# A change to a kernel

A Trainium2 kernel in raw Bass. Each change is traced through the code before it is run; then its result is given, and at the end why.

## The inputs

From the reference program:

~~~python
kernel_name = 'mk_macaron_d1_jaxref_r8_98bd3e'
~~~

The reference program's inputs, by name, type and shape:

~~~text
L0_attn_hidden_states: float32 [2, 1024, 512]
L0_attn_w_qkv: float32 [768, 512]
L0_attn_b_qkv: float32 [768]
L0_attn_w_dense: float32 [512, 512]
L0_attn_b_dense: float32 [512]
L0_ffn_w1: float32 [1792, 512]
L0_ffn_mean_w1: float32 [1792, 512]
L0_ffn_w2: float32 [512, 1792]
L0_ffn_mean_w2: float32 [512, 1792]
L0_ffn_w3: float32 [1792, 512]
L0_ffn_mean_w3: float32 [1792, 512]
~~~

## The kernel

This version passes the check below. Parts that the changes do not touch are left out, as marked.

~~~python
import numpy as np
import concourse.bass as bass
from concourse import mybir
F32 = mybir.dt.float32
F16 = mybir.dt.float16
BF16 = mybir.dt.bfloat16
I32 = mybir.dt.int32
I8 = mybir.dt.int8
ALU = mybir.AluOpType
ACT = mybir.ActivationFunctionType
AX = mybir.AxisListType
P = 128
BATCH, SEQ, HID, INTER = 2, 1024, 512, 1792
HEAD, KV_HEADS, Q_PER_KV = 16, 8, 4
TOKEN_TILES = BATCH * SEQ // P
SEQ_TILES = SEQ // P
HB = HID // P
# ... lines 18 to 25 left out
QKV = ROT + KC
ROWS = 3 * HEAD
MROWS = ROWS + 2
# ... lines 29 to 35 left out
BUF = 4
# ... lines 37 to 71 left out
WIDE_TURNS = [
# ... lines 73 to 80 left out
SINGLE_TURNS = [
# ... lines 82 to 90 left out
TURN = turns(SINGLE_TURNS, [])
WIDE = turns(WIDE_TURNS, [("qk", 0, o) for o in range(3)])
# ... lines 93 to 96 left out
def build(nc, x_in, w1t, m1t, w3t, m3t, w2t, m2t, wqkvt, b_qkv, wdt, b_d, cos_in, sin_in, out):
    from contextlib import ExitStack
    RADD, RMAX = bass.bass_isa.ReduceOp.add, bass.bass_isa.ReduceOp.max
# ... lines 100 to 103 left out
    W_T = HB * INTER * 2
# ... lines 105 to 109 left out
    w1s, w3s, w2s = halves(w_all, 0, HB), halves(w_all, 2 * W_T, HB), halves(w_all, 4 * W_T, IT)
# ... lines 111 to 115 left out
    WB = HB * INTER * 4
    BASE_AT = (B0 + 4096 + WB, B0 + 4096, X0 + TPC * HID * 4)
    wbase = [at(f"wbase{i}", [P, HB * INTER], F32, a) for i, a in enumerate(BASE_AT)]
    wsign = at("wsign", [P, HB * INTER], I8, B0 + 4096 + 2 * WB)
    assert BASE_AT[2] + WB == BASE_AT[1] and B0 + 4096 + 2 * WB + HB * INTER <= D0
    first_h = at("first_h", [P, HB, INTER], F32, BASE_AT[0])
    first_hs = at("first_hs", [P, HB, 2 * INTER], F16, BASE_AT[1])
    w_raw = at("w_raw", [P, 3, HB * INTER], F32, A0)
# ... lines 124 to 131 left out
    xt0 = [at("xt0_hi", [P, HB, CHUNK], F16, D0), at("xt0_lo", [P, HB, CHUNK], F16, D0 + 4096)]
    xt1 = [at("xt1_hi", [P, HB, CHUNK], F16, C0), at("xt1_lo", [P, HB, CHUNK], F16, C0 + 4096)]
# ... lines 134 to 138 left out
    cos = at("cos", [P, SEQ_TILES, HEAD], F32, K0 + 1024)
    sin = at("sin", [P, SEQ_TILES, HEAD], F32, K0 + 1536)
# ... lines 141 to 146 left out
    part = at("part", [P, 4, 2], F32, K0 + 2368)
    allr = at("allr", [P, 4, 2], F32, K0 + 2400)
    wc = at("wc", [P, 5, 6], F32, K0 + 3008)
    scal = at("scal", [P, 8], F32, K0 + 2528)
    rec = at("rec", [P, 4, Q_PER_KV], F32, K0 + 2560)
    rowmaxes = [at(f"rowmax{i}", [P, SEQ_TILES + SEQ_TILES // 2, 2, 2], F32, K0 + a) for i, a in enumerate((2624, 3712))]
    nm = at("nm", [P, 2, 2, 2, SEQ_TILES], F16, K0 + 2816)
# ... lines 154 to 157 left out
    wq = [at("wq_hi", [P, HB, QKV], F16, B0), at("wq_lo", [P, HB, QKV], F16, B0 + 6144)]
    wq_raw = at("wq_raw", [P, HB * QKV], F32, B0 + 12288)
    xt5 = [at("xt5_hi", [P, HB, CHUNK], F16, B0 + 12288), at("xt5_lo", [P, HB, CHUNK], F16, B0 + 16384)]
    xt6 = [at("xt6_hi", [P, HB, CHUNK], F16, B0 + 24576), at("xt6_lo", [P, HB, CHUNK], F16, B0 + 28672)]
# ... lines 162 to 170 left out
    vs = [at(f"vs{i}", [P, SEQ_TILES, 32], F32, W0 + 8192 + i * 1024) for i in range(BUF)]
# ... lines 172 to 174 left out
    context = at("context", [P, SEQ_TILES, KV_HEADS // 2, BATCH, 2 * QW], F32, 0)
# ... lines 176 to 178 left out
    mrow = at("mrow", [8 * SEQ_TILES, P], F16, B0 + 34816)
    probs = [at(f"probs{i}", [P, Q_PER_KV, 512], F32, B0 + i * 8192) for i in range(PBUF)]
    ctx_sb = at("ctx_sb", [P, 512], F32, B0 + 32768)
    wd_raw = at("wd_raw", [P, HB, HID], F32, R0)
    wd_at = [at(f"wd_at{i}", [P, 2, HID], F16, a) for i, a in enumerate((D0 + 6144, D0 + 14336, B0 + 30720, C0 + 6144))]
    wd = [at(f"wd_{n}", [P, HB, HID], F16, R0 + 4096 * i) for i, n in enumerate(("hi", "lo"))]
    bd = at("bd", [P, HID], F32, R0 + 8192)
    ctx_t = [[at(f"ctx_t{n}{i}", [P, HB, P], F16, R0 + 10240 + i * 2048 + j * 1024) for j, n in enumerate(("hi", "lo"))]
# ... lines 187 to 190 left out
    w1b, w3b, w2b = halves(w1b_all, 0, HB), halves(w32b_all, 0, HB), halves(w32b_all, 2 * W_T, IT)
    assert 57344 + 2 * W_T == X0
    ffn2 = working("b", 8192)
    xt1b = [at("xt1b_hi", [P, HB, CHUNK], F16, 0), at("xt1b_lo", [P, HB, CHUNK], F16, 4096)]
    ps = ctx.enter_context(nc.psum_tensor("ps", [P, 8, 512], F32))
    GATE, UP, DOWN, LNT = 0, 1, 2, 6
    PAIR_BANK, SINGLE_BANK, CTX_BANK = 4, 6, 7
    spill = nc.dram_tensor("spill", [P, 6 * W_T // 2], F16)
    def sem(name):
        return ctx.enter_context(nc.semaphore(name))
# ... lines 201 to 210 left out
    part_ready = sem("part_ready")
    allr_ready = sem("allr_ready")
# ... lines 213 to 230 left out
    pair_taken, single_taken, wide_taken = sem("pair_taken"), sem("single_taken"), sem("wide_taken")
# ... lines 232 to 235 left out
    dt_full, ctx_hi_ready, ctx_lo_ready, dense_full, bias_ready, x2_ready = (
        sem("dt_full"), sem("ctx_hi_ready"), sem("ctx_lo_ready"), sem("dense_full"), sem("bias_ready"), sem("x2_ready"))
# ... lines 238 to 245 left out
    def slice_of(w, t, p):
        if w < 2:
            return t.rearrange("p (a b) -> p a b", a=HB)[:, :, 2 * P * p:2 * P * (p + 1)]
        return t.rearrange("p (a b) -> p a b", a=IT)[:, 2 * p:2 * p + 2, :]
    def half(w, j, p):
        return slice_of(w, WEIGHTS[w][0][j].rearrange("p a b -> p (a b)"), p)
    def x_tiles_ready(eng, n):
        if n < 4:
            eng.wait_ge(x_loaded[n], 16)
        elif n < 8:
            eng.wait_ge(resid_ready, TPC * (n - 4) + TPC)
        else:
            eng.wait_ge(x2_ready, TPC * (n - 8) + TPC)
    def xt_of(n):
        return {5: xt5, 6: xt6, 7: xt1}.get(n) or (xt0 if n % 2 == 0 else (xt1b if n >= 8 else xt1))
    LN_AT = {4: 4, 8: 5, 12: 6}
    def taken(use):
        return TURN[use] + 1
# ... lines 264 to 272 stand in the diff
    def _(sp):
        x_rows = x_in.rearrange("(n p) h -> p n h", p=P)
        out_rows = out.rearrange("(n p) h -> p n h", p=P)
        def load_x(c):
            sp.dma_start(x[:, TPC * c:TPC * (c + 1), :], x_rows[:, TPC * c:TPC * (c + 1), :]).then_inc(x_loaded[c], 16)
        load_x(0)
        sources = [(w1t, m1t), (w3t, m3t), (w2t, m2t)]
        def load_piece(w, p, which):
            _, slot, first, n, cols = WEIGHTS[w]
            src = sources[w][which].rearrange("(t p) n -> p t n", p=P)
            per = cols // src.shape[2]
            to = w_raw[:, w, p * cols:(p + 1) * cols] if which == 0 else wbase[slot][:, p * cols:(p + 1) * cols]
            sp.dma_start(to.rearrange("p (t n) -> p t n", t=per), src[:, per * p:per * (p + 1), :])\
                .then_inc((w_loaded if which == 0 else m_loaded)[first + p], 16)
# ... lines 287 to 298 left out
        sp.dma_start(spill.ap(), w_all[:, :]).then_inc(spilled, 16)
        sp.wait_ge(down_full, IT)
        sp.dma_start(wq_raw[:, :].rearrange("p (t n) -> p t n", t=HB), wqkvt.rearrange("(t p) n -> p t n", p=P))\
            .then_inc(wq_loaded, 16)
        sp.dma_start(bq[:, :], b_qkv.partition_broadcast(P)).then_inc(tables_loaded, 16)
        sp.wait_ge(qklo_ready, 2 * TOKEN_TILES)
        sp.wait_ge(v_ready, TOKEN_TILES)
        sp.dma_start(wd_raw[:, :, :], wdt.rearrange("(t p) n -> p t n", p=P)).then_inc(wd_loaded, 16)
        sp.dma_start(bd[:, :], b_d.partition_broadcast(P)).then_inc(wd_loaded, 16)
        for g in range(GROUPS):
            sp.wait_ge(wide_taken, drained(("rowmax", g, 0)))
            for n in range(4):
                i, b = divmod(n, 2)
                at_row = 64 * b + ROWS + i
# ... lines 313 to 319 stand in the diff
                        sp.dma_start(wd[i][:, 2 * n:2 * n + 2, :], wd_at[2 * i + n][:, :, :]).then_inc(wd_placed, 16)
        sp.wait_ge(spilled, 16)
        sp.wait_ge(wide_taken, drained(("qk", GROUPS - 1, 2)))
        sp.dma_start(w1b_all[:, :], spill.ap()[:, 0:W_T]).then_inc(w1_back, 16)
        sp.wait_ge(pv_full, NU * GROUPS)
        sp.wait_ge(single_taken, len(TURN))
        sp.dma_start(w32b_all[:, :], spill.ap()[:, W_T:3 * W_T]).then_inc(w32_back, 16)
        for c in range(CHUNKS):
            sp.wait_ge(resid_ready, TOKEN_TILES + TPC * (c + 1))
            sp.dma_start(out_rows[:, TPC * c:TPC * (c + 1), :], x[:, TPC * c:TPC * (c + 1), :]).then_inc(out_stored, 16)
        sp.wait_ge(out_stored, 16 * CHUNKS)
    @block.gpsimd
    def _(pool):
# ... lines 333 to 361 left out
        def over_partitions(w):
            pool.wait_ge(part_ready, w + 1)
            nc.gpsimd.partition_all_reduce(allr[:, w, 0:1], part[:, w, 0:1], P, RADD).then_inc(allr_ready, 1)
            nc.gpsimd.partition_all_reduce(allr[:, w, 1:2], part[:, w, 1:2], P, RMAX).then_inc(allr_ready, 1)
# ... lines 366 to 377 left out
        for i in range(TOKEN_TILES):
# ... lines 379 to 382 left out
            for lo in (0, H2):
                table = sin[:, i % SEQ_TILES, lo:lo + H2].unsqueeze(1).to_broadcast([P, ROT // HEAD, H2])
# ... lines 385 to 393 left out
        def copy_v(g):
            if g >= GROUPS:
                return
            b, kv = divmod(g, KV_HEADS)
            if g == 0:
                pool.wait_ge(ones_ready, 2 * BUF)
            pool.wait_ge(v_ready, SEQ_TILES * (b + 1))
            if g >= BUF:
                pool.wait_ge(pv_full, NU * (g - BUF + 1))
            nc.gpsimd.tensor_copy(vs[g % BUF][:, :, 0:HEAD], v_all[:, SEQ_TILES * b:SEQ_TILES * (b + 1), kv, :])\
                .then_inc(vs_ready, 1)
        def mask_unit(g, u):
            if not 0 <= g < GROUPS:
                return
            pool.wait_ge(wide_taken, drained(("scores", g, (u, 1))))
# ... lines 409 to 437 stand in the diff
            mask_unit(k - 1, 6)
    @block.scalar
    def _(act):
        dump = ps[:, DOWN:DOWN + 4, :].rearrange("p a b -> p (a b)")
        score_unit = act.alloc_register("score_unit")
        def magnitude(w, p):
            _, slot, first, n, cols = WEIGHTS[w]
            if w < 2:
                act.wait_ge(diff_ready, first + p + 1)
            else:
                act.wait_ge(diff2_ready, p + 1)
            if first + p:
                act.wait_ge(abs_ready, first + p)
# ... lines 451 to 463 left out
        def ln_hi(n, j):
            act.wait_ge(lnt_full, TPC * n + j + 1)
            nc.scalar.copy(xt_of(n)[0][:, :, j * P:(j + 1) * P],
                           ps[:, LNT + j % 2, :].rearrange("p (a b) -> p a b", a=HB)).then_inc(xhi_ready, 1)
        def first_silu(t):
# ... lines 469 to 472 left out
            nc.scalar.activation(first_tile(t), ps[:, FIRST_BANKS[t % 4], :].rearrange("p (a b) -> p a b", a=2),
                                 ACT.Silu, scale=scal[:, 0:1]).then_inc(silu_ready, 1)
# ... lines 475 to 478 left out
        for p in range(4):
            magnitude(0, p)
            sign(0, p)
            if p == 0:
                for j in range(TPC):
                    ln_hi(0, j)
# ... lines 485 to 521 left out
        for j in range(TPC):
            ln_hi(1, j)
        def silu(T, u, bufs):
# ... lines 525 to 527 left out
            nc.scalar.activation(bufs["silu"][u][:, :], ps[:, GATE, :], ACT.Silu, scale=scal[:, 0:1])\
# ... lines 529 to 534 left out
        def ffn(f, bufs):
            for c in range(1 - f, CHUNKS):
# ... lines 537 to 545 left out
                if (f, c) == (0, CHUNKS - 1):
                    for t in range(2, IT):
                        if t in LN_AT:
                            ln_hi(LN_AT[t], 0)
                            ln_hi(LN_AT[t], 1)
                        silu(T0 + t, t % 2, bufs)
                        if t in LN_AT:
                            ln_hi(LN_AT[t], 2)
                            ln_hi(LN_AT[t], 3)
# ... lines 555 to 561 left out
                for t in (IT - 2, IT - 1):
                    if t == IT - 2 and ln is not None:
                        ln_hi(ln, 0)
                        ln_hi(ln, 1)
                    silu(T0 + t, t % 2, bufs)
                    if t == IT - 2 and ln is not None:
                        ln_hi(ln, 2)
                        ln_hi(ln, 3)
                    h_hi(T0 + t, t % 2, bufs)
        ffn(0, ffn1)
        def take_qk(g, o):
# ... lines 573 to 576 left out
            nc.scalar.copy(dst, wide(("qk", g, o))[:, 0, :].bitcast(F16)).then_inc(wide_taken, 1)
# ... lines 578 to 585 left out
        def take_raw(i):
# ... lines 587 to 592 left out
            nc.scalar.activation(qkv_raw[i % 2][:, :].rearrange("p (s n) -> p s n", s=2), ps[:, b0:b0 + 2, 0:QKV // 2],
                                 ACT.Copy, scale=scal[:, 3:4]).then_inc(raw_ready, 1)
        act.wait_ge(spilled, 16)
        for i in range(TOKEN_TILES):
            if i in (6, 7):
                ln_hi(7, 2 * (i - 6))
                ln_hi(7, 2 * (i - 6) + 1)
# ... lines 600 to 608 left out
        def exps(g, u, pair):
# ... lines 610 to 616 left out
            nc.scalar.activation(probs[u % PBUF][:, 2 * pair:2 * pair + 2, 0:q1 - q0],
                                 wide(("scores", g, (u, pair)))[:, :, 0:q1 - q0], ACT.Exp, scale=score_unit)\
                .then_inc(wide_taken, 1)
        def take_rowmax(g):
# ... lines 621 to 625 left out
            nc.scalar.copy(mrow[:, :], wide(("rowmax", g, 0))[0:8 * SEQ_TILES, 0, :].bitcast(F16)[:, 0:P]).then_inc(wide_taken, 1)
        def take_context(g, c):
# ... lines 628 to 632 left out
            nc.scalar.copy(ctx_sb[:, :], ps[:, CTX_BANK, :]).then_inc(ctx_ready, 1)
# ... lines 634 to 656 left out
            exps(k - 1, 3, 0)
            exps(k - 1, 3, 1)
            exps(k - 1, 4, 0)
            exps(k - 1, 4, 1)
            exps(k - 1, 5, 0)
            take_context(k - 1, 0)
            exps(k - 1, 5, 1)
            exps(k - 1, 6, 0)
            exps(k - 1, 6, 1)
        def context_high(i):
            act.wait_ge(dt_full, i + 1)
            act.wait_ge(dense_full, i - 1)
            nc.scalar.copy(ctx_t[i % 2][0][:, :, :].rearrange("p a b -> p (a b)"), ps[:, rows_bank(i), :])\
# ... lines 670 to 678 stand in the diff
        steps = [0]
        def chain(ins):
            steps[0] += 1
            ins.then_inc(dve_chain, 1)
            dve.wait_ge(dve_chain, steps[0])
        def norm_stats(n):
            m = n % 4
            x_tiles_ready(dve, n)
            for j in range(TPC):
                nc.vector.bn_stats(out=stats[:, j, :], in_=x[:, TPC * m + j, :]).then_inc(dve_chain, 1)
            steps[0] += TPC
            dve.wait_ge(dve_chain, steps[0])
            for j in range(TPC):
                nc.vector.bn_aggr(out=mean_var[:, m, j, :], in_=stats[:, j, :]).then_inc(dve_chain, 1)
            steps[0] += TPC
            dve.wait_ge(dve_chain, steps[0])
            var, y, a, b = (nw[:, i, :] for i in range(4))
            chain(nc.vector.tensor_scalar(var, mean_var[:, m, :, 1], EPS, None, ALU.add))
            chain(nc.vector.tensor_scalar(a.bitcast(I32), var.bitcast(I32), 1, None, ALU.logical_shift_right))
            chain(nc.vector.tensor_scalar(y.bitcast(I32), a.bitcast(I32), -1, RSQRT_SEED, ALU.mult, ALU.add))
            for _ in range(3):
                chain(nc.vector.tensor_tensor(out=a, in0=y, in1=y, op=ALU.mult))
                chain(nc.vector.tensor_tensor(out=b, in0=a, in1=var, op=ALU.mult))
                chain(nc.vector.tensor_scalar(a, b, -0.5, 1.5, ALU.mult, ALU.add))
                chain(nc.vector.tensor_tensor(out=y, in0=y, in1=a, op=ALU.mult))
            chain(nc.vector.tensor_scalar(rstd[:, m, :], y, XS, None, ALU.mult))
        def normalised(n):
            m = n % 4
            if n:
                dve.wait_ge(lnt_full, TPC * n)
            for j in range(TPC):
                nc.vector.tensor_scalar(xnorm[j][:, :], x[:, TPC * m + j, :], mean_var[:, m, j, 0:1],
                                        rstd[:, m, j:j + 1], ALU.subtract, ALU.mult).then_inc(xnorm_ready, 1)
        def layer_norm(n):
            norm_stats(n)
            normalised(n)
        def ln_lo(n, j):
            dve.wait_ge(xhi_ready, TPC * n + j + 1)
            nc.vector.tensor_tensor(out=xt_of(n)[1][:, :, j * P:(j + 1) * P],
                                    in0=ps[:, LNT + j % 2, :].rearrange("p (a b) -> p a b", a=HB),
                                    in1=xt_of(n)[0][:, :, j * P:(j + 1) * P], op=ALU.subtract).then_inc(xlo_ready, 1)
        def base_max(w, p):
            _, slot, first, n, cols = WEIGHTS[w]
            dve.wait_ge(m_loaded[first + p], 16)
            nc.vector.tensor_reduce(bmax[:, first + p:first + p + 1], wbase[slot][:, p * cols:(p + 1) * cols],
                                    AX.X, ALU.max, apply_absolute_value=True).then_inc(bmax_ready, 1)
# ... lines 725 to 740 left out
        def weight_parts(w):
# ... lines 742 to 744 left out
            nc.vector.tensor_reduce(part[:, w, 0:1], dabs[:, first:first + n], AX.X, ALU.add)
            nc.vector.tensor_reduce(part[:, w, 1:2], bmax[:, first:first + n], AX.X, ALU.max).then_inc(part_ready, 1)
        def weight_stats(w):
            dve.wait_ge(allr_ready, 2 * (w + 1))
            chain(nc.vector.tensor_scalar(wc[:, w, 0:1], allr[:, w, 0:1], 1.0 / (INTER * HID), None, ALU.mult))
            chain(nc.vector.tensor_tensor(out=wc[:, w, 1:2], in0=wc[:, w, 0:1], in1=allr[:, w, 1:2], op=ALU.add))
# ... lines 751 to 764 left out
        def first_product(t):
# ... lines 766 to 768 left out
            nc.vector.scalar_tensor_tensor(out=tile, in0=ps[:, FIRST_BANKS[t % 4], :].rearrange("p (a b) -> p a b", a=2),
                                           scalar=scal[:, 1:2], in1=tile, op0=ALU.mult, op1=ALU.mult).then_inc(h_ready, 1)
# ... lines 771 to 776 left out
        layer_norm(0)
# ... lines 778 to 780 left out
        for j in range(TPC):
            ln_lo(0, j)
# ... lines 783 to 789 left out
        chain(nc.vector.tensor_scalar(scal[:, 0:1], wc[:, 0, 4:5], 1.0 / XS, None, ALU.mult))
        chain(nc.vector.tensor_scalar(scal[:, 1:2], wc[:, 0, 3:4], 1.0 / (XS * H_BOUND), None, ALU.mult))
# ... lines 792 to 823 left out
        chain(nc.vector.tensor_scalar(scal[:, 4:5], wc[:, 0, 4:5], 0.5 * H_BOUND, wc[:, 1, 4:5], ALU.mult, ALU.mult))
        chain(nc.vector.tensor_tensor(out=scal[:, 2:3], in0=scal[:, 4:5], in1=wc[:, 2, 4:5], op=ALU.mult))
# ... lines 826 to 833 left out
        layer_norm(1)
        for j in range(TPC):
            ln_lo(1, j)
        def product(T, u, bufs):
# ... lines 838 to 842 left out
            nc.vector.scalar_tensor_tensor(out=bufs["h"][u][:, :], in0=ps[:, UP, :], scalar=scal[:, 1:2],
# ... lines 844 to 849 left out
        def residual(f, c):
            dve.wait_ge(down_full, f * CHUNKS * IT + (c + 1) * IT)
            if f == 1:
                dve.wait_ge(x2_ready, TPC * (c + 1))
            for j in range(TPC):
                xi = x[:, TPC * c + j, :]
                nc.vector.scalar_tensor_tensor(out=xi, in0=ps[:, DOWN + j, :], scalar=scal[:, 2:3], in1=xi,
                                               op0=ALU.mult, op1=ALU.add).then_inc(resid_ready, 1)
        def ffn(f, bufs):
            for c in range(1 - f, CHUNKS):
# ... lines 860 to 866 left out
                if (f, c) == (0, CHUNKS - 1):
                    for t in range(2, IT):
                        if t + 2 in LN_AT:
                            norm_stats(LN_AT[t + 2])
                        if t + 1 in LN_AT:
                            normalised(LN_AT[t + 1])
                        if t in LN_AT:
                            for j in range(TPC):
                                ln_lo(LN_AT[t], j)
# ... lines 876 to 878 left out
                if ln is not None:
                    layer_norm(ln)
# ... lines 881 to 885 left out
                if f == 0 and c == 1:
                    dve.wait_ge(wq_loaded, 16)
                    nc.vector.tensor_reduce(part[:, 3, 1:2], wq_raw[:, :], AX.X, ALU.max, apply_absolute_value=True)
                    nc.vector.memset(part[:, 3, 0:1], 0.0).then_inc(part_ready, 1)
                    dve.wait_ge(allr_ready, 8)
                    dve.wait_ge(tables_loaded, 48)
                    chain(nc.vector.tensor_reduce(bqmax[:, :], bq[:, :], AX.X, ALU.max, apply_absolute_value=True))
                    chain(nc.vector.tensor_scalar(wc[:, 3, 1:2], bqmax[:, :], 1.0 / 64, allr[:, 3, 1:2], ALU.mult, ALU.max))
                    power_of_two(3)
                    chain(nc.vector.tensor_scalar(scal[:, 3:4], wc[:, 3, 4:5], 1.0 / XS, None, ALU.mult))
                    assert steps[0] == WQ_READY, steps[0]
                    chain(nc.vector.tensor_scalar(scal[:, 5:6], wc[:, 3, 3:4], XS / M_UNIT, None, ALU.mult))
                    chain(nc.vector.tensor_scalar(wc[:, 4, 0:1], allr[:, 3, 1:2], float(HID), bqmax[:, :], ALU.mult,
# ... lines 899 to 906 left out
                if f == 0 and c == 2:
# ... lines 908 to 913 left out
                    nc.vector.tensor_scalar(brow[:, :], bq[0:64, :], scal[0:64, 5:6], None, ALU.mult).then_inc(brow_ready, 1)
                    nc.vector.memset(row_ones[:, :], M_UNIT / 32).then_inc(brow_ready, 1)
                    dve.wait_ge(brow_ready, 2)
                    nc.vector.scalar_tensor_tensor(out=brow[32:64, :], in0=bq[32:64, :], scalar=scal[32:64, 5:6],
                                                   in1=brow[32:64, :], op0=ALU.mult, op1=ALU.subtract).then_inc(brow_ready, 1)
                for t in (IT - 2, IT - 1):
                    if t == IT - 2 and ln is not None:
                        for j in range(TPC):
                            ln_lo(ln, j)
# ... lines 923 to 926 left out
        def along(i):
# ... lines 928 to 930 left out
            factor = cos[:, i % SEQ_TILES, :].unsqueeze(1).to_broadcast([P, ROT // HEAD, HEAD])
# ... lines 932 to 947 left out
        for i in range(TOKEN_TILES + 1):
            if i in (6, 7):
                ln_lo(7, 2 * (i - 6))
                ln_lo(7, 2 * (i - 6) + 1)
# ... lines 952 to 957 left out
            if i == 2:
                norm_stats(7)
            if i == 4:
                normalised(7)
        def reduce_piece(k, r):
# ... lines 963 to 968 left out
            if kind == "pair":
# ... lines 970 to 972 left out
                src = ps[:, PAIR_BANK:PAIR_BANK + 2, 0:w * len(parts)]
                if len(parts) == 1:
                    dst = rowmax[:, slot, :, j]
                elif len(parts) == 2:
# ... lines 977 to 984 left out
            nc.vector.tensor_reduce(rowmax[:, slot, kind, j:j + 1], ps[:, SINGLE_BANK, 0:w], AX.X, ALU.max)\
                .then_inc(single_taken, 1)
        def split_rowmax(k):
# ... lines 988 to 990 left out
            dve.wait_ge(single_taken, taken(("piece", k, max(r for r in range(NP_) if r not in PAIR_PIECES))))
            half = SEQ_TILES // 2
# ... lines 993 to 998 left out
            top = rowmax[:, 0:SEQ_TILES, :, :].rearrange("p t b j -> p (b j) t")
# ... lines 1000 to 1003 left out
                                           op1=ALU.subtract).then_inc(nm_ready, 1)
        def normalise(g, c):
            if not 0 <= g < GROUPS:
                return
            b, kv = divmod(g, KV_HEADS)
            dve.wait_ge(ctxt_full, g * 2 + c + 1)
            if c or g:
                dve.wait_ge(single_taken, taken(("ctx", g, 0) if c else ("ctx", g - 1, 1)))
            t = ps[:, SINGLE_BANK, :].rearrange("p (t h d) -> p t h d", t=4, h=Q_PER_KV)
            nc.vector.reciprocal(rec[:, :, :], t[:, :, :, HEAD]).then_inc(rec_ready, 1)
            dve.wait_ge(rec_ready, g * 2 + c + 1)
            at_col = QW * (kv % 2)
            dst = context[:, 4 * c:4 * c + 4, kv // 2, b, at_col:at_col + QW].rearrange("p t (h d) -> p t h d", d=HEAD)
# ... lines 1017 to 1027 stand in the diff
            power_of_two(3)
            chain(nc.vector.tensor_tensor(out=scal[:, 4:5], in0=wc[:, 3, 4:5], in1=wc[:, 4, 4:5], op=ALU.mult))
            nc.vector.tensor_copy(wc[:, 3, 1:2], allr[:, 3, 1:2]).then_inc(wd_scaled, 1)
        for k in range(GROUPS):
            reduce_piece(k, 0)
            reduce_piece(k, 1)
            reduce_piece(k, 2)
            reduce_piece(k, 3)
            reduce_piece(k, 4)
            reduce_piece(k, 5)
            reduce_piece(k, 6)
            reduce_piece(k, 7)
            reduce_piece(k, 8)
            reduce_piece(k, 9)
            reduce_piece(k, 10)
            reduce_piece(k, 11)
            reduce_piece(k, 12)
            normalise(k - 2, 0)
            reduce_piece(k, 13)
            reduce_piece(k, 14)
            reduce_piece(k, 15)
            reduce_piece(k, 16)
            reduce_piece(k, 17)
            reduce_piece(k, 18)
            reduce_piece(k, 19)
            reduce_piece(k, 20)
            reduce_piece(k, 21)
            normalise(k - 2, 1)
            reduce_piece(k, 22)
# ... lines 1057 to 1065 stand in the diff
        def context_high(i):
            dve.wait_ge(dt_full, i + 1)
            if i >= 2:
                dve.wait_ge(dense_full, i - 1)
            nc.vector.tensor_copy(ctx_t[i % 2][0][:, :, :].rearrange("p a b -> p (a b)"), ps[:, rows_bank(i), :])\
                .then_inc(ctx_hi_ready, 1)
        def context_low(i):
            dve.wait_ge(ctx_hi_ready, i + 1)
            hi, lo = (t[:, :, :].rearrange("p a b -> p (a b)") for t in ctx_t[i % 2])
            nc.vector.tensor_tensor(out=lo, in0=ps[:, rows_bank(i), :], in1=hi, op=ALU.subtract).then_inc(ctx_lo_ready, 1)
# ... lines 1076 to 1082 stand in the diff
        bias_x(0)
        bias_x(1)
        context_high(1)
        context_low(1)
        bias_x(2)
        bias_x(3)
        add_dense(0)
        context_high(2)
        context_low(2)
# ... lines 1092 to 1102 stand in the diff
        bias_x(8)
        bias_x(9)
        add_dense(3)
        normalise(14, 1)
        context_high(5)
# ... lines 1108 to 1120 stand in the diff
        bias_x(15)
        add_dense(6)
        normalise(15, 1)
        add_dense(7)
        context_low(SEQ_TILES)
        for i in range(SEQ_TILES, TOKEN_TILES):
# ... lines 1127 to 1137 stand in the diff
        mm, tr = nc.tensor.matmul, nc.tensor.transpose
        PASSES = ((0, 0), (0, 1), (1, 0))
        def ln_transpose(n, j):
            q = TPC * n + j
            pe.wait_ge(xnorm_ready, q + 1)
            if q >= 2:
                pe.wait_ge(xlo_ready, q - 1)
            for h in range(HB):
                last = tr(ps[:, LNT + j % 2, h * P:(h + 1) * P], xnorm[j][:, h * P:(h + 1) * P], ident[:, :])
            last.then_inc(lnt_full, 1)
        def up_product(bank, w, xt, t, full):
            for k in range(HB):
                for n, (a, b) in enumerate(PASSES):
                    last = mm(ps[:, bank, :], w[a][:, k, bass.ts(t, P)], xt[b][:, k, :],
                              start=(k == 0 and n == 0), stop=(k == HB - 1 and n == 2))
            last.then_inc(full, 1)
# ... lines 1154 to 1161 left out
        def down(T, t, u, w, bufs, first, last_tile):
# ... lines 1163 to 1165 left out
            for j in range(TPC):
                for n, (a, b) in enumerate(PASSES):
                    last = mm(ps[:, DOWN + j, :], hs[a][:, j * P:(j + 1) * P], w[b][:, t, :],
                              start=(first and n == 0), stop=(last_tile and n == 2))
            last.then_inc(down_full, 1)
        def first_chunk():
# ... lines 1172 to 1186 left out
            for t in range(IT):
# ... lines 1188 to 1190 left out
                for j in range(TPC):
                    for n, (a, b) in enumerate(PASSES):
                        last = mm(ps[:, DOWN + j, :], first_split(t, a)[:, j * P:(j + 1) * P], w2s[b][:, t, :],
                                  start=(t == 0 and n == 0), stop=(t == IT - 1 and n == 2))
                last.then_inc(down_full, 1)
                if t == IT - 3:
                    ln_transpose(1, 0)
                    ln_transpose(1, 1)
            ln_transpose(1, 2)
            ln_transpose(1, 3)
        def ffn(f, bufs, wa, wb, wc_):
            for c in range(1 - f, CHUNKS):
# ... lines 1203 to 1208 left out
                for t in range(2):
# ... lines 1210 to 1215 left out
                    elif c > 1 - f:
                        down(T0 - 1, IT - 1, 1, wc_, bufs, False, True)
                if (f, c) == (0, CHUNKS - 1):
                    for t in range(2, IT):
                        if t in LN_AT:
                            ln_transpose(LN_AT[t], 0)
                            ln_transpose(LN_AT[t], 1)
                        gate(T0 + t, t, wa, xt)
                        if t in LN_AT:
                            ln_transpose(LN_AT[t], 2)
                            ln_transpose(LN_AT[t], 3)
# ... lines 1227 to 1235 left out
                for t in (IT - 2, IT - 1):
                    if t == IT - 2 and ln is not None:
                        ln_transpose(ln, 0)
                        ln_transpose(ln, 1)
                    gate(T0 + t, t, wa, xt)
                    if t == IT - 2 and ln is not None:
                        ln_transpose(ln, 2)
                        ln_transpose(ln, 3)
# ... lines 1244 to 1247 left out
        for j in range(TPC):
            ln_transpose(0, j)
        first_chunk()
        ffn(0, ffn1, w1s, w3s, w2s)
        def single_free(use):
            if TURN[use]:
                pe.wait_ge(single_taken, TURN[use])
        def wide_free(use):
            if WIDE[use] > 1:
                pe.wait_ge(wide_taken, WIDE[use] - 1)
        def transpose_qk(g, o):
# ... lines 1259 to 1261 left out
            if o == 0:
                pe.wait_ge(qkhi_ready, 2 * SEQ_TILES * (b + 1))
                pe.wait_ge(qklo_ready, 2 * SEQ_TILES * (b + 1))
# ... lines 1265 to 1267 left out
            for tt in range(SEQ_TILES):
                if o < 2:
                    h = Q_PER_KV * kv + 2 * o
                    src = parts_q[:, SEQ_TILES * b + tt, h:h + 2, :].rearrange("p h c -> p (h c)")
                    last = tr(bank[:, tt * P:(tt + 1) * P], src, ident16[:, :])
                else:
                    for at_row in (0, 64):
                        last = tr(bank[at_row:at_row + 64, tt * P:(tt + 1) * P], parts_k[:, SEQ_TILES * b + tt, kv, :],
                                  ident16[:, :])
            last.then_inc(qkt_full, 1)
        def qkv(i):
# ... lines 1279 to 1293 left out
            for s in range(2):
                mm(ps[:, 2 * (i % 2) + s, 0:QKV // 2], row_ones[:, :], brow[:, s * QKV // 2:(s + 1) * QKV // 2],
                   start=True, stop=False)
                for k in range(HB):
                    for n, (a, b) in enumerate(PASSES):
                        last = mm(ps[:, 2 * (i % 2) + s, 0:QKV // 2], xt[a][:, k, j * P:(j + 1) * P],
                                  wq[b][:, k, s * QKV // 2:(s + 1) * QKV // 2], start=False,
                                  stop=(k == HB - 1 and n == 2))
            last.then_inc(qkv_full, 1)
        for i in range(TOKEN_TILES):
            if i in (6, 7):
                ln_transpose(7, 2 * (i - 6))
                ln_transpose(7, 2 * (i - 6) + 1)
            qkv(i)
        def partial(bank, off, b, v, qt, j, k0, w):
            return mm(ps[:, bank, off:off + w], qa[v][64 * b:64 * b + ROWS, j, qt * P:(qt + 1) * P],
                      ka[v][64 * b:64 * b + ROWS, k0:k0 + w], start=True, stop=k0 + w < P * (qt + 1))
        def lower(bank, off, b):
            return mm(ps[:, bank, off:off + P], shifted[64 * b:64 * b + 64, 64:192], negmask[64 * b:64 * b + 64, :],
                      start=False, stop=False)
        def upper(bank, off, b):
            return mm(ps[:, bank, off + 64:off + P], shifted[64 * b:64 * b + 64, 0:128],
                      negmask[64 * b:64 * b + 64, 0:64], start=False, stop=True)
        def score_piece(k, r):
# ... lines 1318 to 1321 left out
            if r == 0:
                pe.wait_ge(wide_taken, drained(("qk", k, 2)))
            if kind == "pair":
# ... lines 1325 to 1328 left out
                for qt, slot, j, k0, w in parts:
                    for b in (0, 1):
                        last = partial(PAIR_BANK + b, off, b, v, qt, j, k0, w)
                    off += w
                    if k0 + w == P * (qt + 1):
                        for b in (0, 1):
                            lower(PAIR_BANK + b, off - P, b)
                        for b in (0, 1):
                            last = upper(PAIR_BANK + b, off - P, b)
                last.then_inc(pair_full, 1)
# ... lines 1339 to 1341 left out
            for qt, slot, j, k0, w in parts:
                last = partial(SINGLE_BANK, off, kind, v, qt, j, k0, w)
                if k0 + w == P * (qt + 1):
                    lower(SINGLE_BANK, off + w - P, kind)
                    last = upper(SINGLE_BANK, off + w - P, kind)
                off += w
            last.then_inc(single_full, 1)
        def transpose_rowmax(g):
# ... lines 1350 to 1353 left out
            bank = wide(("rowmax", g, 0))[0:8 * SEQ_TILES, 0, :].bitcast(F16)
            tr(bank[:, 0:P], nm[:, :, :, :, :].rearrange("p i b j t -> p (i b j t)"), ident16[:, :])\
                .then_inc(mt_full, 1)
        def scores_t(g, u, pair):
            if not 0 <= g < GROUPS:
                return
            q0, q1, _ = unit_cols(u)
            kt = UNITS[u][1]
            v = g % BUF
            if u == 0 and pair == 0:
                pe.wait_ge(m_placed, 64 * g + 64)
            wide_free(("scores", g, (u, pair)))
            bank = wide(("scores", g, (u, pair)))
            for b in (0, 1):
                last = mm(bank[:, b, 0:q1 - q0], ka[v][64 * b:64 * b + MROWS, kt * P:(kt + 1) * P],
                          qa[v][64 * b:64 * b + MROWS, pair, q0:q1], start=True, stop=True)
            last.then_inc(st_full, 1)
        def values(g, u):
# ... lines 1372 to 1375 left out
            pe.wait_ge(wide_taken, drained(("scores", g, (u, 1))))
# ... lines 1377 to 1383 left out
            for h in range(Q_PER_KV):
                last = mm(ps[32 * h:32 * h + 32, CTX_BANK, at:512], vs[g % BUF][:, kt, :],
                          probs[u % PBUF][:, h, 0:q1 - q0], start=first, stop=u in (3, NU - 1))
            last.then_inc(pv_full, 1)
        def transpose_context(g, c):
# ... lines 1389 to 1392 left out
            for j in range(4):
                last = tr(ps[:, SINGLE_BANK, j * P:(j + 1) * P], ctx_sb[:, j * P:(j + 1) * P], ident[:, :])
            last.then_inc(ctxt_full, 1)
# ... lines 1396 to 1456 left out
            score_piece(k, 21)
            values(k - 1, 3)
            transpose_context(k - 2, 1)
            scores_t(k - 1, 5, 1)
            score_piece(k, 22)
            scores_t(k - 1, 6, 0)
            score_piece(k, 23)
            values(k - 1, 4)
            score_piece(k, 24)
            scores_t(k - 1, 6, 1)
        def transpose_rows(i):
            b, tt = divmod(i, SEQ_TILES)
            if tt % 4 == 0:
# ... lines 1470 to 1481 stand in the diff
        def project(i, q):
            if i == 0 and q == 0:
                pe.wait_ge(wd_placed, 64)
# ... lines 1485 to 1577 stand in the diff
        values(15, 7)
        scores_t(15, 10, 0)
        project(6, 0)
        values(15, 8)
        scores_t(15, 10, 1)
        project(6, 1)
        values(15, 9)
        scores_t(15, 11, 0)
        transpose_rows(7)
        scores_t(15, 11, 1)
# ... lines 1588 to 1607 stand in the diff
        pe.wait_ge(w1_back, 16)
        pe.wait_ge(w32_back, 16)
        ffn(1, ffn2, w1b, w3b, w2b)
    ctx.close()
SLICES = IT // 2
LN_STEPS = 4 + 4 + 3 + 12 + 1
WEIGHT_STEPS = 2 + 6
SCAL_READY = LN_STEPS + WEIGHT_STEPS + 2
WQ_READY = SCAL_READY + 2 * WEIGHT_STEPS + 2 + 2 * LN_STEPS + 2 + 6 + 1
def rotation_tables():
    inv = (1.0 / np.float32(1000000.0) ** (np.arange(0, HEAD, 2, dtype=np.float32) / np.float32(HEAD))).astype(np.float32)
    f = np.outer(np.arange(SEQ, dtype=np.float32), inv).astype(np.float32)
    c, s = np.cos(f).astype(np.float32), np.sin(f).astype(np.float32)
# ... lines 1621 to 1644 left out
~~~

## The check

Each version is built for the chip and then run in the instruction-level simulator with its race detector on. The run must end, and the outputs must be finite and agree with the reference within bounds. A version can fail by a data race, a semaphore race, a deadlock, NaN or inf, wrong values, a read of memory that it has not written, or a refusal by the build. The simulator fills memory that was never written with NaN and refuses most reads of bytes that still belong to an earlier tile.

## Change 1, to the kernel above

~~~diff
--- before.py
+++ after.py
@@ -264,9 +264,7 @@
     def drained(use):
         return WIDE[use] + 1
     def rows_bank(i):
-        return PAIR_BANK if i < SEQ_TILES else PAIR_BANK + i % 2
-    def dense_bank(i):
-        return PAIR_BANK + 1 if i < SEQ_TILES else i % 2
+        return PAIR_BANK + i % 2
     def wide(use):
         return ps[:, 2 * (WIDE[use] % 2):2 * (WIDE[use] % 2) + 2, :]
     @block.sync
@@ -313,7 +311,7 @@
                 sp.dma_start(qa[g % BUF][at_row:at_row + 1, :, :].rearrange("r j (t q) -> r (j t) q", q=P),
                              mrow[2 * SEQ_TILES * n:2 * SEQ_TILES * (n + 1), :])\
                     .then_inc(m_placed, 16)
-            if g == 4:
+            if g == 7:
                 sp.wait_ge(wdlo_ready, HB)
                 for i in range(2):
                     for n in range(2):
@@ -409,29 +407,36 @@
             p = probs[u % PBUF][:, :, 0:P]
             nc.gpsimd.affine_select(out=p, in_=p, compare_op=ALU.is_ge, fill=0.0, base=0,
                                     pattern=[[0, Q_PER_KV], [1, P]], channel_multiplier=-1).then_inc(diag_ready, 1)
-        def dense_high(n):
+        def dense_scaled(n):
             if n == 0:
                 pool.wait_ge(wd_scaled, 1)
             chain(nc.gpsimd.tensor_scalar(wd_raw[:, n, :], wd_raw[:, n, :], wc[:, 3, 3:4], None, ALU.mult))
+        def dense_high(n):
             nc.gpsimd.tensor_copy(wd_at[n // 2][:, n % 2, :], wd_raw[:, n, :]).then_inc(wdhi_ready, 1)
         def dense_low(n):
             pool.wait_ge(wdhi_ready, n + 1)
             nc.gpsimd.tensor_tensor(out=wd_at[2 + n // 2][:, n % 2, :], in0=wd_raw[:, n, :], in1=wd_at[n // 2][:, n % 2, :],
                                     op=ALU.subtract).then_inc(wdlo_ready, 1)
-        pool.wait_ge(part_ready, 5)
-        nc.gpsimd.partition_all_reduce(allr[:, 3, 1:2], part[:, 3, 1:2], P, RMAX).then_inc(allr_ready, 1)
+        def dense_bound():
+            pool.wait_ge(part_ready, 5)
+            nc.gpsimd.partition_all_reduce(allr[:, 3, 1:2], part[:, 3, 1:2], P, RMAX).then_inc(allr_ready, 1)
         for k in range(GROUPS + 2):
             mask_unit(k - 2, 7)
             mask_unit(k - 2, 8)
+            if k == 2:
+                dense_bound()
+            if k == 4:
+                for n in range(HB):
+                    dense_scaled(n)
+            if k == 5:
+                for n in range(HB):
+                    dense_high(n)
+            if k == 6:
+                for n in range(HB):
+                    dense_low(n)
             mask_unit(k - 1, 0)
             mask_unit(k - 1, 1)
             copy_v(k)
-            if k == 2:
-                for n in range(HB):
-                    dense_high(n)
-            if k == 3:
-                for n in range(HB):
-                    dense_low(n)
             mask_unit(k - 1, 2)
             mask_unit(k - 1, 3)
             mask_unit(k - 1, 5)
@@ -670,9 +675,9 @@
                 .then_inc(ctx_hi_ready, 1)
         for i in range(SEQ_TILES, TOKEN_TILES):
             context_high(i)
-            if i in (12, 13):
-                ln_hi(8, 2 * (i - 12))
-                ln_hi(8, 2 * (i - 12) + 1)
+            if i in (10, 11):
+                ln_hi(8, 2 * (i - 10))
+                ln_hi(8, 2 * (i - 10) + 1)
         ffn(1, ffn2)
     @block.vector
     def _(dve):
@@ -1017,11 +1022,10 @@
             nc.vector.tensor_tensor(out=dst, in0=t[:, :, :, 0:HEAD],
                                     in1=rec[:, :, :].unsqueeze(3).to_broadcast([P, 4, Q_PER_KV, HEAD]),
                                     op=ALU.mult).then_inc(single_taken, 1)
-        def dense_bound():
+        def largest_dense():
             dve.wait_ge(wd_loaded, 32)
             nc.vector.tensor_reduce(part[:, 3, 1:2], wd_raw[:, :, :].rearrange("p t n -> p (t n)"), AX.X, ALU.max,
-                                    apply_absolute_value=True)\
-                .then_inc(part_ready, 1)
+                                    apply_absolute_value=True).then_inc(part_ready, 1)
         def dense_scale():
             dve.wait_ge(allr_ready, 9)
             chain(nc.vector.tensor_copy(wc[:, 3, 1:2], allr[:, 3, 1:2]))
@@ -1057,9 +1061,9 @@
             reduce_piece(k, 23)
             reduce_piece(k, 24)
             split_rowmax(k)
-            if k == 0:
-                dense_bound()
             if k == 1:
+                largest_dense()
+            if k == 2:
                 dense_scale()
         def bias_x(i):
             nc.vector.tensor_tensor(out=x[:, i, :], in0=x[:, i, :], in1=bd[:, :], op=ALU.add).then_inc(bias_ready, 1)
@@ -1076,7 +1080,7 @@
         def add_dense(i):
             dve.wait_ge(dense_full, i + 1)
             dve.wait_ge(bias_ready, i + 1)
-            nc.vector.scalar_tensor_tensor(out=x[:, i, :], in0=ps[:, dense_bank(i), :], scalar=scal[:, 4:5], in1=x[:, i, :],
+            nc.vector.scalar_tensor_tensor(out=x[:, i, :], in0=ps[:, rows_bank(i), :], scalar=scal[:, 4:5], in1=x[:, i, :],
                                            op0=ALU.mult, op1=ALU.add).then_inc(x2_ready, 1)
         context_high(0)
         context_low(0)
@@ -1092,11 +1096,11 @@
         bias_x(4)
         bias_x(5)
         add_dense(1)
+        normalise(14, 0)
         context_high(3)
         context_low(3)
         bias_x(6)
         bias_x(7)
-        normalise(14, 0)
         add_dense(2)
         context_high(4)
         context_low(4)
@@ -1108,13 +1112,15 @@
         context_low(5)
         bias_x(10)
         bias_x(11)
+        normalise(15, 0)
         add_dense(4)
-        normalise(15, 0)
+        norm_stats(8)
         context_high(6)
         context_low(6)
         bias_x(12)
         bias_x(13)
         add_dense(5)
+        normalised(8)
         context_high(7)
         context_low(7)
         bias_x(14)
@@ -1127,11 +1133,9 @@
             if i + 1 < TOKEN_TILES:
                 context_low(i + 1)
             add_dense(i)
-            if i == 8:
-                layer_norm(8)
-            if i in (12, 13):
-                ln_lo(8, 2 * (i - 12))
-                ln_lo(8, 2 * (i - 12) + 1)
+            if i in (10, 11):
+                ln_lo(8, 2 * (i - 10))
+                ln_lo(8, 2 * (i - 10) + 1)
         ffn(1, ffn2)
     @block.tensor
     def _(pe):
@@ -1470,12 +1474,8 @@
                 pe.wait_ge(single_taken, taken(("ctx", GROUPS * (b + 1) // BATCH - 1, tt // 4)))
             if i == 0:
                 pe.wait_ge(pair_taken, NPAIR * GROUPS)
-            elif i <= SEQ_TILES:
-                pe.wait_ge(ctx_lo_ready, i)
-            elif i == SEQ_TILES + 1:
-                pe.wait_ge(x2_ready, SEQ_TILES)
-            else:
-                pe.wait_ge(ctx_lo_ready, i - 1)
+            elif i >= 2:
+                pe.wait_ge(x2_ready, i - 1)
             for q in range(HB):
                 last = tr(ps[:, rows_bank(i), q * P:(q + 1) * P], context[:, tt, q, b, :], ident[:, :])
             last.then_inc(dt_full, 1)
@@ -1485,93 +1485,87 @@
             if q == 0:
                 pe.wait_ge(ctx_hi_ready, i + 1)
                 pe.wait_ge(ctx_lo_ready, i + 1)
-                if 0 < i < SEQ_TILES:
-                    pe.wait_ge(x2_ready, i)
-                elif i in (SEQ_TILES, SEQ_TILES + 1):
-                    pe.wait_ge(wide_taken, len(WIDE))
-                elif i:
-                    pe.wait_ge(x2_ready, i - 1)
             for n, (a, b) in enumerate(PASSES):
-                last = mm(ps[:, dense_bank(i), :], ctx_t[i % 2][a][:, q, :], wd[b][:, q, :], start=(q == 0 and n == 0),
+                last = mm(ps[:, rows_bank(i), :], ctx_t[i % 2][a][:, q, :], wd[b][:, q, :], start=(q == 0 and n == 0),
                           stop=(q == HB - 1 and n == 2))
             if q == HB - 1:
                 last.then_inc(dense_full, 1)
         scores_t(14, 7, 0)
-        transpose_rows(0)
-        project(0, 0)
         values(14, 5)
         scores_t(14, 7, 1)
-        project(0, 1)
         scores_t(14, 8, 0)
-        transpose_rows(1)
+        transpose_rows(0)
         scores_t(14, 8, 1)
-        project(0, 2)
+        project(0, 0)
         values(14, 6)
         transpose_rowmax(15)
         scores_t(14, 9, 0)
-        project(0, 3)
+        project(0, 1)
         scores_t(14, 9, 1)
-        project(1, 0)
+        transpose_rows(1)
         values(14, 7)
         scores_t(14, 10, 0)
-        project(1, 1)
+        project(0, 2)
         values(14, 8)
         scores_t(14, 10, 1)
-        transpose_rows(2)
+        project(0, 3)
+        project(1, 0)
         values(14, 9)
         scores_t(14, 11, 0)
-        project(1, 2)
+        project(1, 1)
         scores_t(14, 11, 1)
-        project(1, 3)
+        transpose_rows(2)
         values(14, 10)
         scores_t(15, 0, 0)
-        project(2, 0)
+        project(1, 2)
         scores_t(15, 0, 1)
-        project(2, 1)
+        project(1, 3)
         values(14, 11)
         scores_t(15, 1, 0)
-        transpose_rows(3)
+        project(2, 0)
         transpose_context(14, 0)
         scores_t(15, 1, 1)
-        project(2, 2)
+        project(2, 1)
         values(15, 0)
         scores_t(15, 2, 0)
+        transpose_rows(3)
+        scores_t(15, 2, 1)
+        project(2, 2)
+        scores_t(15, 3, 0)
         project(2, 3)
-        scores_t(15, 2, 1)
-        project(3, 0)
-        scores_t(15, 3, 0)
-        project(3, 1)
         values(15, 1)
         scores_t(15, 3, 1)
+        project(3, 0)
+        project(3, 1)
+        scores_t(15, 4, 0)
         transpose_rows(4)
-        scores_t(15, 4, 0)
-        project(3, 2)
         values(15, 2)
         scores_t(15, 4, 1)
+        project(3, 2)
+        scores_t(15, 5, 0)
         project(3, 3)
-        scores_t(15, 5, 0)
-        project(4, 0)
         values(15, 3)
         transpose_context(14, 1)
         scores_t(15, 5, 1)
+        project(4, 0)
+        scores_t(15, 6, 0)
         project(4, 1)
-        scores_t(15, 6, 0)
-        transpose_rows(5)
         values(15, 4)
         scores_t(15, 6, 1)
+        transpose_rows(5)
+        scores_t(15, 7, 0)
         project(4, 2)
-        scores_t(15, 7, 0)
-        project(4, 3)
         transpose_context(15, 0)
         values(15, 5)
         scores_t(15, 7, 1)
+        project(4, 3)
+        scores_t(15, 8, 0)
         project(5, 0)
-        scores_t(15, 8, 0)
+        scores_t(15, 8, 1)
         project(5, 1)
-        scores_t(15, 8, 1)
-        transpose_rows(6)
         values(15, 6)
         scores_t(15, 9, 0)
+        transpose_rows(6)
         project(5, 2)
         scores_t(15, 9, 1)
         project(5, 3)
@@ -1588,20 +1582,21 @@
         project(6, 2)
         values(15, 10)
         values(15, 11)
-        transpose_rows(8)
         project(6, 3)
         project(7, 0)
         transpose_context(15, 1)
         project(7, 1)
+        transpose_rows(8)
         project(7, 2)
         project(7, 3)
         for i in range(SEQ_TILES, TOKEN_TILES):
             if i + 1 < TOKEN_TILES:
                 transpose_rows(i + 1)
-            if i in (12, 13):
+            if i in (10, 11):
                 pe.wait_ge(ctx_ready, 2 * GROUPS)
-                ln_transpose(8, 2 * (i - 12))
-                ln_transpose(8, 2 * (i - 12) + 1)
+                pe.wait_ge(single_taken, len(TURN))
+                ln_transpose(8, 2 * (i - 10))
+                ln_transpose(8, 2 * (i - 10) + 1)
             for q in range(HB):
                 project(i, q)
         pe.wait_ge(x2_ready, TOKEN_TILES)
~~~

### Trace

1. The hunks, in order.
- `rows_bank(i)` becomes `4 + i % 2` for all i; `dense_bank` is removed.
- SP: the `wd_at` to `wd` placement moves from g == 4 to g == 7 (`wdlo_ready`, `wd_placed`).
- Pool: `dense_scaled` is split from `dense_high`; the all-reduce becomes `dense_bound` at k == 2; scaled, high and low run at k == 4, 5, 6 (`part_ready`, `allr_ready`, `wd_scaled`, `wdhi_ready`).
- ACT: `ln_hi(8, ·)` moves from i = 12, 13 to i = 10, 11.
- DVE: `largest_dense` at k == 1, `dense_scale` at k == 2.
- DVE: `add_dense` reads `rows_bank(i)`; `normalise(14, 0)` and `normalise(15, 0)` move earlier; `norm_stats(8)` and `normalised(8)` move into the fixed sequence; `ln_lo(8, ·)` at i = 10, 11.
- PE: `transpose_rows(i)` waits `x2_ready >= i - 1` for i >= 2; `project` loses its `x2_ready` and `wide_taken` waits and writes `rows_bank(i)`; the tail is reordered; `ln_transpose(8, ·)` at i = 10, 11 gains a wait on `single_taken`.

2. Shared bank, reuse. Tile i uses bank 4 + i % 2 for transpose, then projection.
- `project(i, 0)` waits `ctx_hi_ready` and `ctx_lo_ready >= i + 1`, so both readers of the transposed rows are done before `start=True` overwrites the bank.
- `transpose_rows(2)` writes bank 4 after `x2_ready >= 1`, which `add_dense(0)`, the last reader of bank 4, increments. i = 9 waits 8 (`add_dense(7)`, bank 5); i = 15 waits 14 (`add_dense(13)`, bank 5).
- `transpose_rows(1)` writes bank 5 with no wait, but follows i = 0's `pair_taken >= NPAIR * GROUPS` on the same queue.
- A transpose into the other bank falls inside a projection group, for example `transpose_rows(1)` between `project(0, 1)` and `project(0, 2)`. The Trainium skill, PSUM — Partial Sum Buffer, states that a first matmul clears the written-bits of its own bank only. Bank 4's group is unharmed.

3. Can the new `x2_ready` wait cycle for i <= 7? `transpose_rows(i)` needs `add_dense(i - 2)`, which needs `project(i - 2, 3)`. PE order: `project(0, 3)` before `transpose_rows(2)`, `project(1, 3)` before 3, `project(2, 3)` before 4, `project(3, 3)` before 5, `project(4, 3)` before 6, `project(5, 3)` before 7. DVE lines ahead of each add:
- `add_dense(0)` follows `context_low(1)`; `transpose_rows(1)` is earlier.
- `add_dense(2)` follows `normalise(14, 0)`; `transpose_context(14, 0)` precedes `transpose_rows(4)`. But `context_high(3)` now stands behind `normalise(14, 0)`, and `transpose_context(14, 0)` also precedes `project(3, 0)`.
- `add_dense(4)` follows `normalise(14, 1)` and `normalise(15, 0)`; both transposes precede `transpose_rows(6)`.
- `norm_stats(8)` waits `x2_ready >= TPC * 0 + TPC` = 4; adds 0 to 4 are issued before it.
- `normalised(8)` waits `lnt_full >= 32`, from `ln_transpose(7, 3)` long before.
No cycle appears among these.

4. `transpose_rows(8)`: b = 1, tt = 0, `GROUPS * 2 // 2 - 1` = 15, so it waits for `("ctx", 15, 0)`, from `normalise(15, 0)`, and for `x2_ready >= 7`, from `add_dense(6)`. `project(6, 3)` now precedes it. DVE order is `add_dense(6)`, `normalise(15, 1)`, `add_dense(7)`, `context_low(8)`. PE issues `transpose_context(15, 1)`, `transpose_rows(8)`, `project(7, 3)`. Each wait has its producer ahead of it.

5. The final loops, by hand. Printed DVE loop: `context_low(i + 1)`, then `add_dense(i)`. PE loop: `transpose_rows(i + 1)`, layer-norm transposes, `project(i, ·)`.
- i = 8: PE `transpose_rows(9)` waits `x2_ready >= 8`, met by `add_dense(7)`. ACT `context_high(9)` waits `dt_full >= 10`, `dense_full >= 8`. DVE `context_low(9)`, then `add_dense(8)` after `project(8, 3)`.
- i = 9: `transpose_rows(10)` waits `x2_ready >= 9`, `add_dense(8)`, done in the trip before.
- i = 10: PE `transpose_rows(11)` (needs `add_dense(9)`), then `ln_transpose(8, 0)`, q = 32, waits `xnorm_ready >= 33` and `xlo_ready >= 31`; q = 33 waits 34 and 32. All are met by `normalised(8)` and `ln_lo(7, ·)`. ACT does `context_high(10)`, then `ln_hi(8, 0)`, `ln_hi(8, 1)`, then `context_high(11)`. DVE does `context_low(11)`, `add_dense(10)`, `ln_lo(8, 0)`, `ln_lo(8, 1)`. `ln_hi` needs only PE's transposes, issued before `project(10, ·)`, and `project(10, 0)` needs `ctx_lo_ready >= 11`, from trip 9.
- i = 11: `transpose_rows(12)` waits `add_dense(10)`; q = 34 waits `xlo_ready >= 33`, which `ln_lo(8, 0)` gives right after it. `project(11, ·)` follows.
- i = 15: no transpose; `add_dense(15)` ends at `x2_ready` = 16.
The loops run through.

6. Banks 6 and 7 for `ln_transpose(8, ·)`. Bank 7 is guarded by `ctx_ready >= 2 * GROUPS`, bank 6 by the new `single_taken >= len(TURN)`. `xt_of(8)` is `xt0` at D0 to D0 + 8192, covering `wd_at[0]` at D0 + 6144; its placement finishes before `wd_placed >= 64` in `project(0, 0)`, upstream of `ln_hi(8, ·)`. The address of `xnorm` is left out, so the earlier `normalised(8)` cannot be tested against attention buffers.

7. `dense_bound` and `dense_scale`: is there a cycle? Pool k = 2 waits `part_ready >= 5` after `mask_unit(0, 8)` and before `mask_unit(1, 0)` and `copy_v(2)`. DVE gives it after `split_rowmax(1)`. DVE trip 1 needs `score_piece(1, ·)`; PE trip 1 holds `values(0, u)` for u up to 4, needing masks from Pool trip 1 only. DVE trip 2 contains `normalise(0, 1)`, and PE trip 2 contains `values(1, 3)` before `score_piece(2, 22)`; those need Pool past `dense_bound`, which depends only on DVE trip 1. `dense_scale` then waits `allr_ready >= 9`. Pool k = 4 waits `wd_scaled`, given at the end of DVE trip 2, which needs Pool trip 2 only. No cycle forms.

8. `wd_raw` ordering. `largest_dense` reads it; `dense_scaled` overwrites it after `wd_scaled`, downstream of `part_ready`. Each scaled write is chained, so `dense_high` at k = 5 reads finished data; `dense_low` waits `wdhi_ready >= n + 1`. `dense_scale` increments `wd_scaled` after its chained steps.

9. Placement. `wd` overlays `wd_raw` at R0; SP waits `wdlo_ready >= 4`, after all four lows and highs. SP stalls after placing group 7's rows. Pool k = 6 needs scores up to group 4, so it is free of group 8's placement. `wd_at` at B0 + 30720 ends at B0 + 32768, where `ctx_sb` starts; it now stays live to g = 7 instead of 4. `PBUF` and the users of D0 and C0 during attention are left out.

10. `normalise(14, 0)` and `normalise(15, 0)` keep their mutual order with `normalise(14, 1)`, so `rec_ready` counts 29, 30, 31, 32 in sequence and `single_taken` turns are unchanged. `transpose_context` order on PE is 14/0, 14/1, 15/0, 15/1 as before.

11. Weighing. No fault was found in the printed lines. The riskiest new access is `transpose_rows(i)` overwriting the bank `add_dense(i - 2)` reads, closed by `pe.wait_ge(x2_ready, i - 1)`. The remaining doubt lies in the unseen `xnorm` address and the unseen PE waits. The version is expected to pass.

Verdict before the run: it passes the check (chance of passing: 77 in 100).

### Result

The version passed the check.

## Why change 1 passed

A near version deadlocked:

~~~text
DeadlockException: Deadlock detected!
simulate(): machine quiescent with 19 timeline(s) still parked — deadlock:
  Core 0: DVE waits for PE, PE waits for DVE.
  The program has branches, so an instruction said to be still to come may never run.
  Core 0: DVE is stuck at I-5466 (EventSemaphore, just before kernel.py:1083): dense_full (Sem197) is 6 and must be >= 7. PE I-14232 (Matmult, kernel.py:1489) would add 1, but comes 6 instructions after I-14226, where PE is stuck; 9 more instructions would add to it.
[cut]
~~~

From that version to this one:

~~~diff
--- before.py
+++ after.py
@@ -1583,9 +1583,9 @@
         values(15, 10)
         values(15, 11)
-        transpose_rows(8)
         project(6, 3)
         project(7, 0)
         transpose_context(15, 1)
         project(7, 1)
+        transpose_rows(8)
         project(7, 2)
         project(7, 3)
~~~

The new `pe.wait_ge(x2_ready, i - 1)` in `transpose_rows(i)` is met by `add_dense(i - 2)`, which waits `dense_full >= i - 1`. Only the last matmul of `project(i - 2, 3)` gives that count. The rule comes from the code: PE must issue `project(i - 2, 3)` before `transpose_rows(i)`. This version does so for i = 2 to 15.

The two versions differ at i = 8, and the line that keeps it right is `transpose_rows(8)` standing after `project(6, 3)`.

The near version left it ahead. `add_dense(6)` then waits for `dense_full >= 7`, as in the message: "is 6 and must be >= 7". PE is stuck at I-14226, and the message is cut before naming the wait. The code leaves `x2_ready >= 7`: the other wait of `transpose_rows(8)`, on `single_taken`, is met by `normalise(15, 0)`, which DVE issues ahead of `add_dense(6)`. I-14232 lies 6 instructions later, which fits four transposes followed by three matmuls. The 9 further increments are tiles 7 to 15.

The kernel before the change had the same early position. There the wait was `ctx_lo_ready >= 8`, given by `context_low(7)` ahead of `add_dense(6)`, so no cycle formed.

The same `x2_ready` wait keeps the transpose off the bank that `add_dense(i - 2)` still reads; no version without it is shown. The pass is a simulator result and settles nothing about the chip.

The trace in hindsight. Step 4 decided it: it tied `x2_ready >= 7` to `add_dense(6)` and noted "`project(6, 3)` now precedes it", the order the near version lacked. Step 3 made the same test for i = 2 to 7 and step 5 for the final loop.

Step 7 rested partly on left-out lines of the PE loop. TPC = 4 and GROUPS = 16 were inferred, not printed. The pass settles, for the simulator, the doubts in steps 6 and 9 over the `xnorm` address, `PBUF` and the longer life of `wd_at`.

To carry over. When a change makes a PE instruction wait on a semaphore whose producer itself waits on a later PE result, check for every index of the hand-ordered sequence that this result is issued ahead of the waiting instruction, especially where the fixed sequence meets the loop.
